# A change to a kernel

A Trainium2 kernel in raw Bass. Each change is traced through the code before it is run; then its result is given, and at the end why.

## The inputs

The reference program's inputs, by name, type and shape:

~~~text
x: float32 [128, 128, 384]
adj: float32 [128, 128, 128]
L0_gnn_Wl: float32 [2, 384, 384]
L0_gnn_bl: float32 [2, 384]
L0_gnn_Ws: float32 [2, 384, 384]
L0_gnn_bs: float32 [2, 384]
L0_gnn_Wr: float32 [2, 384, 384]
L0_gnn_br: float32 [2, 384]
L0_gnn_ln_w: float32 [2, 384]
L0_gnn_ln_b: float32 [2, 384]
L0_ffn_enc_w: float32 [384, 64]
L0_ffn_enc_b: float32 [64]
L0_ffn_sw_w: float32 [64, 8]
L0_ffn_sw_b: float32 [8]
L0_ffn_w1: float32 [8, 384, 64]
L0_ffn_b1: float32 [8, 64]
L0_ffn_w2: float32 [8, 64, 384]
L0_ffn_b2: float32 [8, 384]
~~~

## The kernel

This version passes the check below. Parts that the changes do not touch are left out, as marked.

~~~python
from contextlib import ExitStack
import numpy as np
import concourse.bass as bass
from concourse import mybir
F32 = mybir.dt.float32
F32R = mybir.dt.float32r
I32 = mybir.dt.int32
U32 = mybir.dt.uint32
ALU = mybir.AluOpType
ACT = mybir.ActivationFunctionType
AX_X = mybir.AxisListType.X
P = 128
# ... lines 13 to 18 left out
def build(nc, x, adj, Wl, bl, Ws, bs, Wr, br, ln_w, ln_b,
          enc_w, enc_b, sw_w, sw_b, w1, b1, w2, b2, out):
    B, S, D = x.shape
    L = Wl.shape[0]
    C = D // P
    E, _, R = w1.shape
# ... lines 25 to 32 left out
    BATCH = 4
# ... lines 34 to 38 left out
    with ctx:
        def sb(name, shape, dt=F32, where=ctx):
            return where.enter_context(nc.sbuf_tensor(name, shape, dt))
        def sem(name):
            return ctx.enter_context(nc.semaphore(name))
# ... lines 44 to 46 left out
        bank = [ctx.enter_context(nc.psum_tensor(f"bank{k}", [P, 512], F32)) for k in range(8)]
# ... lines 48 to 62 left out
        route_done, route_w_made, route_made = sem("route_done"), sem("route_w_made"), sem("route_made")
        w2_cleared, w2_high_made, w2_spare_made, w2_low_made = map(sem, (
# ... lines 65 to 67 left out
        ids_made, pads_cleared, row_consts = sem("ids_made"), sem("pads_cleared"), sem("row_consts")
        ends_done, ends_ready, tiles_ready = sem("ends_done"), sem("ends_ready"), sem("tiles_ready")
        gnn_ctx = ExitStack()
        with gnn_ctx:
# ... lines 72 to 103 left out
            bn = ring_sb(2, "bn", [P, 6])
            mv = ring_sb(2, "mv", [P, 2])
# ... lines 106 to 112 stand in the diff
            enc_in = sb("enc_in", [P, C, R], F32, gnn_ctx)
            encT = sb("encT", [R, C, P], F32, gnn_ctx)
# ... lines 115 to 121 left out
            earlier = sb("earlier", [P, P], F32, gnn_ctx)
            minus_half = sb("minus_half", [P, 1], F32, gnn_ctx)
            route_w = sb("route_w", [P, C, E], F32, gnn_ctx)
# ... lines 125 to 145 left out
            x_loaded = [sem(f"x_loaded{k}") for k in range(2)]
            xres_loaded = sem("xres_loaded")
# ... lines 148 to 154 stand in the diff
            carried, first_added, second_added, third_added, counts_ready = map(sem, (
                "carried", "first_added", "second_added", "third_added", "counts_ready"))
            places_done, placed_done, dest_done, ids_done, ids_moved, dest_ready = map(sem, (
                "places_done", "placed_done", "dest_done", "ids_done", "ids_moved", "dest_ready"))
# ... lines 159 to 163 left out
            hT_done, hT_ready, hThi_ready, hTlo_ready = map(sem, ("hT_done", "hT_ready", "hThi_ready", "hTlo_ready"))
            scores_done, max_done, negmax_ready, exp_done = map(sem, ("scores_done", "max_done", "negmax_ready", "exp_done"))
            delta_ready, own_ready, deltaT_done, deltaThi_ready, deltaTlo_ready = map(sem, (
                "delta_ready", "own_ready", "deltaT_done", "deltaThi_ready", "deltaTlo_ready"))
            uphi_ready, downhi_ready, uplo_ready, downlo_ready = map(sem, (
                "uphi_ready", "downhi_ready", "uplo_ready", "downlo_ready"))
            denom_done, denomsq_done = map(sem, ("denom_done", "denomsq_done"))
            opened = sem("opened")
            selfseed_ready, leftseed_ready, rightseed_ready = map(sem, ("selfseed_ready", "leftseed_ready", "rightseed_ready"))
            self_done, left_done, right_done, ctx_done = map(sem, ("self_done", "left_done", "right_done", "ctx_done"))
            selfterm_ready, lefthi_ready, leftlo_ready, righthi_ready, rightlo_ready = map(sem, (
                "selfterm_ready", "lefthi_ready", "leftlo_ready", "righthi_ready", "rightlo_ready"))
            bn_done, stats_done, eps_added, scale_ready, centred, tail_done, relu_done = map(sem, (
                "bn_done", "stats_done", "eps_added", "scale_ready", "centred", "tail_done", "relu_done"))
            x1_ready = sem("x1_ready")
            hT_bank, turned_bank, score_bank = bank[0], bank[1], bank[7]
            left_bank, right_bank, self_bank = bank[2], bank[3], bank[4]
            ctx_banks = (bank[5], bank[6])
# ... lines 182 to 188 stand in the diff
            weight_banks = (bank[4], bank[5], bank[6])
            LAG = 2
            UNITS = L * B
# ... lines 192 to 194 left out
            TURN_LAG, LOGIT_LAG, CHOICE_LAG, PLACE_LAG, SCATTER_LAG = LAG + 2, LAG + 3, LAG + 4, LAG + 5, LAG + 6
            def place(s, l):
                if l == 0:
                    return s if isinstance(s, int) and s < LAG else s * 2 - LAG
                return s + B if isinstance(s, int) and s + LAG >= B else s * 2 + (LAG + 1)
            def known(s, l, key):
                return None if isinstance(s, int) and not 0 <= s < B else (s, l, key)
# ... lines 202 to 207 left out
            def second(i, key, half):
                if isinstance(i, int) and i < LAG:
# ... lines 210 to 214 left out
            def slots(i, key):
                for half in range(2):
                    u, w, v = around(i, key, half)
                    if u or (isinstance(i, int) and i == B + LAG and half == 0):
# ... lines 219 to 221 left out
            def number(u, half):
                n = place(u[0], u[1])
                return n, n % 2 if isinstance(n, int) else half
            def later(n):
                return not isinstance(n, int) or n > 0
# ... lines 227 to 236 left out
            def batch_end(i, key, lag):
                s = sample(i, key, lag)
                return s if s and s[1] % BATCH == BATCH - 1 else None
# ... lines 240 to 249 left out
            def after(s, batches):
                return not isinstance(s, int) or s >= batches * BATCH
# ... lines 252 to 260 left out
            with nc.Block() as block:
# ... lines 262 to 323 left out
                def _(pe):
                    def turn_h(v, n):
# ... lines 326 to 330 left out
                        if later(n):
                            pe.wait_ge(hThi_ready, n)
                        rows = h0 if l == 0 else h1[key % 2]
                        for c in range(C):
                            last = pe.transpose(hT_bank[:, c * P:(c + 1) * P], rows[:, c * P:(c + 1) * P], ident[:])
                        last.then_inc(hT_done, 1)
                    def scores(n):
# ... lines 338 to 340 left out
                        for c in range(C):
                            hc = hT[:, c * P:(c + 1) * P]
                            last = pe.matmul(score_bank[:, SCORES], hc, hc, start=(c == 0), stop=(c == C - 1))
                        last.then_inc(scores_done, 1)
                    def project(o, l, m, k):
                        for c in range(C):
                            hi, lo = hT_hi[k][:, c * P:(c + 1) * P], hT_lo[k][:, c * P:(c + 1) * P]
                            w_hi, w_lo = wT_hi[:, l, m, c, :], wT_lo[:, l, m, c, :]
                            pe.matmul(o, hi, w_hi, start=False, stop=False, skip_group_check=True)
                            pe.matmul(o, hi, w_lo, start=False, stop=False, skip_group_check=True)
                            last = pe.matmul(o, lo, w_hi, start=False, stop=(c == C - 1), skip_group_check=True)
                        return last
                    def project_self(u, n, k):
                        pe.wait_ge(hThi_ready, n + 1)
# ... lines 355 to 363 left out
                    def turn_delta(n):
                        pe.wait_ge(delta_ready, n + 1)
                        if isinstance(n, int) and n == 1:
                            pe.wait_ge(route_made, 1)
                        if later(n):
                            pe.wait_ge(deltaTlo_ready, n)
                        pe.transpose(turned_bank[:, TURNED], delta[:], ident[:]).then_inc(deltaT_done, 1)
                    def aggregate(n, k):
# ... lines 372 to 377 left out
                        pe.matmul(o, up_hi, left_hi[:], start=False, stop=False, skip_group_check=True)
                        pe.matmul(o, up_hi, left_lo[:], start=False, stop=False, skip_group_check=True)
                        pe.wait_ge(rightlo_ready, n + 1)
                        pe.wait_ge(downhi_ready, n + 1)
                        pe.matmul(o, down_hi, right_hi[:], start=False, stop=False, skip_group_check=True)
                        pe.matmul(o, down_hi, right_lo[:], start=False, stop=False, skip_group_check=True)
                        pe.wait_ge(uplo_ready, n + 1)
                        pe.matmul(o, up_lo, left_hi[:], start=False, stop=False, skip_group_check=True)
                        pe.wait_ge(downlo_ready, n + 1)
                        pe.matmul(o, down_lo, right_hi[:], start=False, stop=True, skip_group_check=True
                                  ).then_inc(ctx_done, 1)
                    def turn_x1_first(s, k, n):
# ... lines 390 to 418 stand in the diff
                        pe.wait_ge(one_hot_ready, s + 1)
                        if after(s, 1):
                            pe.wait_ge(placed_done, s + 1 - BATCH)
# ... lines 422 to 425 left out
                    def make_router():
                        pe.wait_ge(const_in, 16 * CONST_LOADS)
                        for c in range(C):
                            last = pe.transpose(setup_bank[0:R, c * P:(c + 1) * P], enc_in[:, c, :], ident[:])
                        last.then_inc(encT_done, 1)
# ... lines 431 to 436 left out
                    def turn_weights(l):
                        pe.wait_ge(wt_in[l], 16 * 3)
                        for m in range(3):
                            for dc in range(C):
# ... lines 441 to 443 left out
                                for oc in range(C):
                                    last = pe.transpose(weight_banks[n % 3][:, oc * P:(oc + 1) * P],
                                                        stage[:, m, l, oc, dc * P:(dc + 1) * P], ident[:])
                                last.then_inc(wT_done, 1)
                    def open_banks():
# ... lines 449 to 451 left out
                        for b in (left_bank, right_bank, self_bank, *ctx_banks):
                            last = pe.matmul(b[:, 0:D], ident_r[:], wT_hi[:, 0, 0, 0, :], start=True, stop=True)
                        last.then_inc(opened, 1)
                    def step(i, key):
                        for half, u, _, v, t in slots(i, key):
# ... lines 457 to 460 left out
                                project_right(u, n, odd)
# ... lines 462 to 473 stand in the diff
                                turn_h(t, n + 2)
                            if turning:
                                turn_x1_last(*turning, n + 2 if t else UNITS)
# ... lines 477 to 481 left out
                            if u and isinstance(i, int) and i == 0:
# ... lines 483 to 494 left out
                    pe.wait_ge(placed_done, B)
# ... lines 496 to 498 left out
                def _(act):
                    def exponentials(n, odd):
                        act.wait_ge(negmax_ready, n + 1)
                        act.activation(score_bank[:, EXPO], score_bank[:, SCORES], ACT.Exp, bias=neg_max[odd][:, 0:1],
                                       scale=float(D) ** -0.5, accum_out=exp_sum[odd][:, 0:1]).then_inc(exp_done, 1)
                    def seed_left(u, n):
                        if later(n):
                            act.wait_ge(leftlo_ready, n)
                            act.wait_ge(lefthi_ready, n)
                        act.copy(left_bank[:, 0:D], bias_rep[0][:, u[1], :]).then_inc(leftseed_ready, 1)
                    def seed_right(u, n):
                        if later(n):
                            act.wait_ge(rightlo_ready, n)
                            act.wait_ge(righthi_ready, n)
                        act.copy(right_bank[:, 0:D], bias_rep[2][:, u[1], :]).then_inc(rightseed_ready, 1)
                    def seed_self(u, n):
                        if later(n):
                            act.wait_ge(selfterm_ready, n)
                        act.copy(self_bank[:, 0:D], bias_rep[1][:, u[1], :]).then_inc(selfseed_ready, 1)
                    def self_term(n, odd):
                        act.wait_ge(self_done, n + 1)
                        act.wait_ge(own_ready, n + 1)
                        if not isinstance(n, int) or n > 1:
# ... lines 522 to 524 left out
                    def normalise_x(s, k):
                        act.wait_ge(ln1_scale_ready, s + 1)
                        if later(s):
# ... lines 528 to 530 left out
                    def high_left(n):
                        act.wait_ge(left_done, n + 1)
                        if later(n):
                            act.wait_ge(ctx_done, n)
                        act.copy(left_hi[:], left_bank[:, 0:D]).then_inc(lefthi_ready, 1)
                    def high_right(n):
                        act.wait_ge(right_done, n + 1)
                        act.copy(right_hi[:], right_bank[:, 0:D]).then_inc(righthi_ready, 1)
                    def high_deltaT(n):
                        act.wait_ge(deltaT_done, n + 1)
# ... lines 541 to 566 stand in the diff
                            act.wait_ge(odds_sum_done, s + 1 - BATCH)
                        act.activation(odds[:].rearrange("p t e -> p (t e)"), below[:].rearrange("p t e -> p (t e)"),
                                       ACT.Exp, scale=-1.0).then_inc(odds_ready, BATCH)
                    def split_w2(e, copy):
                        if copy == 0:
# ... lines 572 to 574 left out
                            act.copy(w2_spare_top[e % 2][R:P, :], w2_top[R:P, e, :].bitcast(F32)).then_inc(w2_spare_made, 1)
                        elif copy == 1:
                            act.copy(w2_spare_bottom[e % 2][R:P, :], w2_bottom[R:P, e, :].bitcast(F32)
                                     ).then_inc(w2_spare_made, 1)
                        elif copy == 2:
                            act.copy(w2_top[0:R, e, :], w2_top[0:R, e, :].bitcast(F32))
                        else:
                            act.wait_ge(w2_spare_made, 2 * (e + 1))
                            act.copy(w2_bottom[0:LOW, e, :], w2_bottom[0:LOW, e, :].bitcast(F32)).then_inc(w2_high_made, 1)
                    def high_weights(l):
                        for m in range(3):
                            for dc in range(C):
                                n = (l * 3 + m) * C + dc
                                act.wait_ge(wT_done, n + 1)
                                act.copy(wT_hi[:, l, m, dc, :], weight_banks[n % 3][:, 0:D]).then_inc(wT_hi_made, 1)
                    def step(i, key):
                        for half, u, _, v, t in slots(i, key):
                            n = passed(i)
                            finished = half == 1 and sample(i, key, LAG + 1)
                            turned_over = half == 0 and sample(i, key, LOGIT_LAG)
                            compared = half == 0 and batch_end(i, key, CHOICE_LAG)
                            if u:
                                n, odd = number(u, half)
                                exponentials(n, odd)
                                seed_left(u, n)
                                seed_right(u, n)
# ... lines 601 to 607 stand in the diff
                                seed_self(v, n + 1)
                            if w2_turn(i, half):
# ... lines 610 to 613 left out
                                relu(finished[0])
                            if u:
# ... lines 616 to 622 stand in the diff
                    act.dma_start(sw_in[:], sw_w).then_inc(const_in, 16)
# ... lines 624 to 635 stand in the diff
                @block.vector
                def _(dve):
                    def x_stats(s, k):
                        dve.wait_ge(x_loaded[k], 8 * (s - k) + 16)
                        if later(s):
                            dve.wait_ge(ln1_stats_done, s)
                        dve.bn_stats(ln1_bn[:], x_in[k][:]).then_inc(ln1_bn_done, 1)
                    def x_moments(s):
                        dve.wait_ge(ln1_bn_done, s + 1)
                        if later(s):
                            dve.wait_ge(ln1_scale_ready, s)
                        dve.nop(nofuse=True)
                        dve.bn_aggr(ln1_mv[:], ln1_bn[:]).then_inc(ln1_stats_done, 1)
                    def row_maximum(n, odd):
                        dve.wait_ge(scores_done, n + 1)
                        dve.tensor_reduce(row_max[odd][:], score_bank[:, SCORES], AX_X, ALU.max).then_inc(max_done, 1)
# ... lines 652 to 654 left out
                    def masked_sums(u, n, odd):
# ... lines 656 to 658 left out
                        if later(n):
                            dve.wait_ge(deltaT_done, n)
                        if not isinstance(n, int) or n > 1:
                            dve.wait_ge(denom_done, n - 1)
                            dve.wait_ge(selfterm_ready, n - 1)
                        dve.tensor_tensor_reduce(delta[:], score_bank[:, EXPO], adj_in[key % ADJS][:], 1.0, 0.0,
# ... lines 665 to 668 left out
                    def denominator(n, odd):
                        dve.wait_ge(delta_ready, n + 1)
                        if not isinstance(n, int) or n > 1:
# ... lines 672 to 682 left out
                    def centre(w, n, odd):
                        dve.wait_ge(stats_done, n + 1)
                        o = ctx_banks[odd][:, 0:D]
                        dve.scalar_tensor_tensor(o, o, mv[odd][:, 0:1], gamma[:, w[1], :],
                                                 ALU.subtract, ALU.mult).then_inc(centred, 1)
                    def scale_shift(w, n, odd):
# ... lines 689 to 695 left out
                        else:
                            if later(s):
# ... lines 698 to 701 left out
                    def low_left(n):
                        dve.wait_ge(lefthi_ready, n + 1)
                        dve.tensor_tensor(left_lo[:], left_bank[:, 0:D], left_hi[:].bitcast(F32), ALU.subtract
                                          ).then_inc(leftlo_ready, 1)
                    def low_right(n):
                        dve.wait_ge(righthi_ready, n + 1)
                        dve.tensor_tensor(right_lo[:], right_bank[:, 0:D], right_hi[:].bitcast(F32), ALU.subtract
                                          ).then_inc(rightlo_ready, 1)
                    def low_deltaT(n):
                        dve.wait_ge(deltaThi_ready, n + 1)
                        if later(n):
                            dve.wait_ge(downlo_ready, n)
                        dve.tensor_tensor(turned_lo[:], turned_bank[:, TURNED], turned_hi[:].bitcast(F32),
                                          ALU.subtract).then_inc(deltaTlo_ready, 1)
                    def residual(s, k):
                        dve.wait_ge(relu_done, s + 1)
                        dve.wait_ge(xres_loaded, 16 * (s + 1))
                        if not isinstance(s, int) or s >= RING:
                            dve.wait_ge(scattered[k], 16 // RING * (s - k))
                        dve.tensor_tensor(rows[:, k, 0:D], tail_out[:], x_res[:], ALU.add).then_inc(x1_ready, 1)
                    def low_weights(l):
                        for m in range(3):
                            for dc in range(C):
                                n = (l * 3 + m) * C + dc
                                dve.wait_ge(wT_hi_made, n + 1)
                                dve.tensor_tensor(wT_lo[:, l, m, dc, :], weight_banks[n % 3][:, 0:D],
                                                  wT_hi[:, l, m, dc, :].bitcast(F32),
                                                  ALU.subtract).then_inc(wT_lo_made, 1)
                    def x1_stats(s, k):
                        dve.wait_ge(x1_ready, s + 1)
                        if later(s):
                            dve.wait_ge(x1_stats_done, s)
                        dve.bn_stats(x1_bn[:], rows[:, k, 0:D]).then_inc(x1_bn_done, 1)
                        dve.wait_ge(x1_bn_done, s + 1)
                        if later(s):
# ... lines 737 to 745 stand in the diff
                        dve.tensor_tensor(neg_logits[:], logits_of.rearrange("p (t e) -> p t e", e=E),
                                          rows[:, first:first + BATCH, SCALE].unsqueeze(2).broadcast_to([P, BATCH, E]),
                                          ALU.mult).then_inc(logits_read, BATCH)
                        dve.wait_ge(logits_read, s + 1)
                        dve.tensor_tensor(neg_logits[:], neg_logits[:],
                                          route_nb[:].unsqueeze(1).broadcast_to([P, BATCH, E]), ALU.add
                                          ).then_inc(neg_ready, BATCH)
                    def compare_logits(s):
                        dve.wait_ge(neg_ready, s + 1)
                        dve.tensor_reduce(lowest[:], neg_logits[:], AX_X, ALU.min).then_inc(lowest_done, BATCH)
                        dve.wait_ge(lowest_done, s + 1)
                        if after(s, 1):
                            dve.wait_ge(odds_ready, s + 1 - BATCH)
                            dve.wait_ge(key_done, s + 1 - BATCH)
                        dve.tensor_tensor(below[:], neg_logits[:], lowest[:].unsqueeze(2).broadcast_to([P, BATCH, E]),
                                          ALU.subtract).then_inc(below_ready, BATCH)
                    def weigh(s, k):
# ... lines 763 to 766 left out
                        if after(s, 1):
# ... lines 768 to 773 left out
                    def choose(s):
# ... lines 775 to 777 left out
                        if after(s, 1):
# ... lines 779 to 782 left out
                    def read_places(s):
                        dve.wait_ge(places_done, s + 1)
                        if after(s, 1):
                            dve.wait_ge(dest_done, s + 1 - BATCH)
                        dve.tensor_tensor(placed[:], places_of.rearrange("p (t e) -> p t e", e=E), one_hot[:], ALU.mult
                                          ).then_inc(placed_done, BATCH)
# ... lines 789 to 796 left out
                    def destinations(s, k):
                        first = k - (BATCH - 1)
                        dve.wait_ge(ids_done, s + 1)
                        dve.wait_ge(placed_done, s + 1)
# ... lines 801 to 805 left out
                    def low_w2(e, part):
                        dve.wait_ge(w2_high_made, e + 1)
                        if part == 0:
                            dve.tensor_tensor(w2_top[R:P, e, :], w2_top[R:P, e, :].bitcast(F32),
                                              w2_spare_top[e % 2][R:P, :].bitcast(F32), ALU.subtract
                                              ).then_inc(w2_low_made, 1)
                        else:
                            dve.tensor_tensor(w2_bottom[LOW:P, e, :], w2_bottom[LOW:P, e, :].bitcast(F32),
                                              w2_spare_bottom[e % 2][LOW:P, :].bitcast(F32), ALU.subtract
                                              ).then_inc(w2_low_made, 1)
                    def tile_table():
# ... lines 817 to 820 left out
                        dve.tensor_tensor(o["held"][:], ends_of[0:1, :], o["bases"][:], ALU.subtract).then_inc(table, 1)
# ... lines 822 to 850 left out
                        dve.wait_ge(table, 12)
                        dve.tensor_scalar(tile_row[:], o["row"][:], float(TAIL), None, ALU.min).then_inc(tiles_ready, 1)
# ... lines 853 to 858 stand in the diff
                        dve.wait_ge(ident_made, 1)
                        dve.tensor_copy(ident_r[:], ident[:]).then_inc(ident_r_made, 1)
                    def centre_encoder():
# ... lines 862 to 867 left out
                        dve.tensor_scalar(encT[:], turned_enc.rearrange("r (c p) -> r c p", c=C), enc_mean[:, 0:1], None,
                                          ALU.subtract).then_inc(encT_made, 1)
                    def router():
                        dve.wait_ge(route_done, 1)
                        by_chunk = route_parts[:, 0:C * E].rearrange("p (c e) -> p c e", c=C)
                        dve.tensor_scalar(route_w[:], by_chunk, -1.0, None, ALU.mult).then_inc(route_w_made, 1)
# ... lines 874 to 887 stand in the diff
                            counted = half == 1 and batch_end(i, key, PLACE_LAG)
                            if half == 0 and isinstance(i, int) and i < LAG:
                                x_stats(i + 2, key % 2)
                                x_moments(i + 2)
# ... lines 892 to 897 stand in the diff
                                denominator(n, odd)
                            if w:
# ... lines 900 to 903 left out
                            if half == 0 and known(i + 2, 0, key + 2) and not (isinstance(i, int) and i < LAG):
# ... lines 905 to 910 left out
                            if w2_turn_before(i, half):
# ... lines 912 to 930 stand in the diff
                                choose(chosen[0])
# ... lines 932 to 943 left out
                    def first_steps(i, key):
                        step(i, key)
                        if isinstance(i, int) and i == 0:
# ... lines 947 to 955 left out
                def _(pool):
                    def split_hT(n, odd):
                        pool.wait_ge(hThi_ready, n + 1)
                        if not isinstance(n, int) or n > 1:
                            pool.wait_ge(right_done, n - 1)
                        pool.tensor_tensor(hT_lo[odd][:], hT[:], hT_hi[odd][:].bitcast(F32), ALU.subtract
                                           ).then_inc(hTlo_ready, 1)
                    def x1_scale(s, k):
                        pool.wait_ge(x1_stats_done, s + 1)
                        if later(s):
                            pool.wait_ge(x1_rstd_done, s)
                        pool.nop(nofuse=True)
# ... lines 968 to 1004 left out
                    def cut_high(n):
                        pool.wait_ge(deltaThi_ready, n + 1)
# ... lines 1007 to 1009 left out
                        pool.affine_select(out=deltaT_hi[:, 0:P], in_=turned_hi[:], compare_op=ALU.is_gt, fill=0.0,
                                           base=0, pattern=[[-1, P]], channel_multiplier=1).then_inc(uphi_ready, 1)
                        pool.affine_select(out=deltaT_hi[:, P:2 * P], in_=turned_hi[:], compare_op=ALU.is_gt, fill=0.0,
                                           base=0, pattern=[[1, P]], channel_multiplier=-1).then_inc(downhi_ready, 1)
                    def cut_low(n):
                        pool.wait_ge(deltaTlo_ready, n + 1)
                        pool.nop(nofuse=True)
                        pool.affine_select(out=deltaT_lo[:, 0:P], in_=turned_lo[:], compare_op=ALU.is_gt, fill=0.0,
                                           base=0, pattern=[[-1, P]], channel_multiplier=1).then_inc(uplo_ready, 1)
                        pool.affine_select(out=deltaT_lo[:, P:2 * P], in_=turned_lo[:], compare_op=ALU.is_gt, fill=0.0,
                                           base=0, pattern=[[1, P]], channel_multiplier=-1).then_inc(downlo_ready, 1)
# ... lines 1021 to 1037 left out
                    def x_scale(s):
# ... lines 1039 to 1048 left out
                        pool.nop(nofuse=True)
                        pool.tensor_scalar(ln1_shift[:], ln1_mv[:, 0:1], ln1_scale[:, 0:1], -1.0,
                                           ALU.mult, ALU.mult).then_inc(ln1_scale_ready, 1)
                    def step(i, key):
                        for half, u, w, _, t in slots(i, key):
                            if half == 0 and isinstance(i, int) and i < LAG:
# ... lines 1055 to 1061 left out
                            chosen = half == 0 and batch_end(i, key, PLACE_LAG)
# ... lines 1063 to 1069 left out
                            if half == 0 and known(i + 2, 0, key + 2) and not (isinstance(i, int) and i < LAG):
# ... lines 1071 to 1078 left out
                    pool.nop(nofuse=True)
                    pool.affine_select(out=ident[:], in_=ident[:], compare_op=ALU.not_equal, fill=1.0,
                                       base=0, pattern=[[-1, P]], channel_multiplier=1).then_inc(ident_made, 1)
                    x_scale(0)
                    split_hT(0, 0)
                    x_scale(1)
# ... lines 1085 to 1090 stand in the diff
                    pool.iota(ids[:], pattern=[[P, BATCH]], base=0, channel_multiplier=1,
                              allow_small_or_imprecise_dtypes=True).then_inc(ids_made, 1)
                    pool.wait_ge(pads_cleared, 1)
                    pool.iota(pads[:].bitcast(I32)[:, :, ID], pattern=[[1, T]], base=TOKENS, channel_multiplier=T
                              ).then_inc(pads_made, 1)
                    for name, pattern in (("starts", [[0, E], [TILE, TILES_OF]]), ("numbers", [[1, TILES], [0, E]]),
                                          ("bases", [[CAP, E]]), ("lower", [[1, E], [-1, E]])):
                        pool.iota(one_row[name][:], pattern=pattern, base=0, channel_multiplier=0,
                                  allow_small_or_imprecise_dtypes=True).then_inc(row_consts, 1)
                    pool.wait_ge(row_consts, 4)
                    pool.nop(nofuse=True)
# ... lines 1102 to 1105 left out
        with ffn_ctx:
# ... lines 1107 to 1121 left out
            n2_act_ready, n2_dve_ready, turned, first_copied, last_copied = map(sem, (
                "n2_act_ready", "n2_dve_ready", "turned", "first_copied", "last_copied"))
            w1_picked, b1_picked, hidden_done, gelu_ready, gelu_top_ready, gelu_bottom_ready = map(sem, (
# ... lines 1125 to 1142 left out
            with nc.Block() as block:
# ... lines 1144 to 1164 left out
                def _(pe):
                    def turn(j, k):
# ... lines 1167 to 1172 left out
                        for c in range(C):
                            o = first[:, c * TILE:(c + 1) * TILE] if c < 2 else last_bank[:, 0:TILE]
                            for t in range(T):
                                last = pe.transpose(o[:, t * P:(t + 1) * P],
                                                    n2_rows[k % 2][:, t, c * P:(c + 1) * P], ident[:])
                        last.then_inc(turned, 1)
                    def hidden(j, k):
# ... lines 1180 to 1185 left out
                        for c in range(C):
                            last = pe.matmul(o, w1_pick[k % 2][:, c, :, :].rearrange("p h r -> p (h r)"),
                                             n2T[k % 2][:, c, :], start=(c == 0), stop=(c == C - 1))
                        last.then_inc(hidden_done, 1)
# ... lines 1190 to 1212 left out
                def _(act):
# ... lines 1214 to 1220 left out
                    def pick_w1(j, k):
# ... lines 1222 to 1229 left out
                        act.copy(b1_pick[k % 2][:], b1_col[:, bass.ds(e, 1)]).then_inc(b1_picked, 1)
# ... lines 1231 to 1340 left out
~~~

## The check

Each version is built for the chip and then run in the instruction-level simulator with its race detector on. The run must end, and the outputs must be finite and agree with the reference within bounds. A version can fail by a data race, a semaphore race, a deadlock, NaN or inf, wrong values, a read of memory that it has not written, or a refusal by the build. The simulator fills memory that was never written with NaN and refuses most reads of bytes that still belong to an earlier tile.

## Change 1, to the kernel above

~~~diff
--- before.py
+++ after.py
@@ -106,7 +106,10 @@
             rows = sb("rows", [P, RING, WORDS], F32, gnn_ctx)
             row_words = rows[:].bitcast(I32)
             pads = sb("pads", [P, T, WORDS], F32, gnn_ctx)
-            x1T = sb("x1T", [P, D], F32, gnn_ctx)
+            x1T_hi, x1T_lo = (sb(n, [P, D], F32R, gnn_ctx) for n in ("x1T_hi", "x1T_lo"))
+            route_pair = sb("route_pair", [P, C, 2 * E], F32R, gnn_ctx)
+            logit_rows = sb("logit_rows", [P, P], F32, gnn_ctx)
+            pair_sums = sb("pair_sums", [P, BATCH, E], F32, gnn_ctx)
             x1_bn = sb("x1_bn", [P, 6], F32, gnn_ctx)
             x1_mv = sb("x1_mv", [P, 2], F32, gnn_ctx)
             x1_t = sb("x1_t", [P, 1], F32, gnn_ctx)
@@ -148,7 +151,9 @@
             adj_loaded = [sem(f"adj_loaded{k}") for k in range(ADJS)]
             x1_bn_done, x1_stats_done, x1_eps_added, x1_rstd_done, x1_scale_ready = map(sem, (
                 "x1_bn_done", "x1_stats_done", "x1_eps_added", "x1_rstd_done", "x1_scale_ready"))
-            x1T_done, x1T_ready, logits_done, logits_read = map(sem, ("x1T_done", "x1T_ready", "logits_done", "logits_read"))
+            x1T_done, x1Thi_ready, x1Tlo_ready, logits_done, rows_taken, logits_turned, logits_read = map(sem, (
+                "x1T_done", "x1Thi_ready", "x1Tlo_ready", "logits_done", "rows_taken", "logits_turned", "logits_read"))
+            sums_built = sem("sums_built")
             neg_ready, lowest_done, below_ready, odds_ready, odds_sum_done, prob_ready = map(sem, (
                 "neg_ready", "lowest_done", "below_ready", "odds_ready", "odds_sum_done", "prob_ready"))
             key_done, best_done, one_hot_ready = map(sem, ("key_done", "best_done", "one_hot_ready"))
@@ -182,7 +187,9 @@
             setup_bank = bank[1]
             SCORES, EXPO, TURNED = slice(0, P), slice(P, 2 * P), slice(0, P)
             TURNED_X1, TURNED_X1_LAST = slice(2 * P, 4 * P), slice(3 * P, 4 * P)
-            logits_of = score_bank[:, 2 * P:2 * P + BATCH * E]
+            PART = P // BATCH
+            logit_rows_of = hT_bank[0:2 * E, TURNED_X1_LAST]
+            logits_of = turned_bank[:, P:P + BATCH * E]
             places_of = score_bank[:, 2 * P + BATCH * E:2 * P + 2 * BATCH * E]
             ends_of = score_bank[:, 2 * P + 2 * BATCH * E:2 * P + 2 * BATCH * E + E]
             route_parts = setup_bank[:, C * P:C * P + (C + 1) * E]
@@ -390,29 +397,38 @@
                         pe.wait_ge(x1_ready, s + 1)
                         pe.wait_ge(deltaTlo_ready, n)
                         if later(s):
-                            pe.wait_ge(x1T_ready, s)
+                            pe.wait_ge(x1Tlo_ready, s)
                         for c in range(2):
                             pe.transpose(turned_bank[:, (2 + c) * P:(3 + c) * P], rows[:, k, c * P:(c + 1) * P], ident[:])
                     def turn_x1_last(s, k, n):
                         pe.wait_ge(hThi_ready, n)
+                        if later(s):
+                            pe.wait_ge(rows_taken, s)
                         pe.transpose(hT_bank[:, TURNED_X1_LAST], rows[:, k, 2 * P:3 * P], ident[:]).then_inc(x1T_done, 1)
                     def score_bank_free(n, u):
                         if u or n == UNITS:
                             pe.wait_ge(delta_ready, n + 1 if u else n)
                         else:
                             pe.wait_ge(exp_done, n + 1)
-                    def logits(s, k, n, u):
-                        pe.wait_ge(x1T_ready, s + 1)
-                        score_bank_free(n, u)
-                        if not u:
-                            pe.wait_ge(placed_done, (s - PLACE_LAG + LOGIT_LAG) // BATCH * BATCH)
-                        if not isinstance(s, int) or s >= BATCH:
-                            pe.wait_ge(logits_read, s - k % BATCH)
-                        o = logits_of[:, k % BATCH * E:(k % BATCH + 1) * E]
+                    def logits(s, k, n):
+                        pe.wait_ge(x1Thi_ready, s + 1)
+                        pe.wait_ge(x1Tlo_ready, s + 1)
+                        pe.wait_ge(hThi_ready, n)
                         for c in range(C):
-                            last = pe.matmul(o, x1T[:, c * P:(c + 1) * P], route_w[:, c, :],
-                                             start=(c == 0), stop=(c == C - 1))
+                            pe.matmul(logit_rows_of, route_pair[:, c, :], x1T_hi[:, c * P:(c + 1) * P],
+                                      start=(c == 0), stop=False, skip_group_check=True)
+                        for c in range(C):
+                            last = pe.matmul(logit_rows_of[0:E, :], route_pair[:, c, 0:E], x1T_lo[:, c * P:(c + 1) * P],
+                                             start=False, stop=(c == C - 1), skip_group_check=True)
                         last.then_inc(logits_done, 1)
+                    def turn_logits(s, k, n):
+                        pe.wait_ge(rows_taken, s + 1)
+                        pe.wait_ge(sums_built, 3)
+                        pe.wait_ge(deltaTlo_ready, n)
+                        if after(s, 1):
+                            pe.wait_ge(logits_read, s + 1 - BATCH)
+                        pe.matmul(logits_of, logit_rows[:], pair_sums[:].rearrange("p t e -> p (t e)"),
+                                  start=True, stop=True).then_inc(logits_turned, BATCH)
                     def places(s, k, n, u):
                         score_bank_free(n, u)
                         pe.wait_ge(counts_ready, s + 1)
@@ -462,12 +478,15 @@
                             turning = half == 1 and sample(i, key, TURN_LAG)
                             routed = half == 0 and sample(i, key, LOGIT_LAG)
                             counted = half == 1 and batch_end(i, key, PLACE_LAG)
+                            scored = half == 1 and batch_end(i, key, LOGIT_LAG)
                             if routed:
-                                logits(*routed, n, u)
+                                logits(*routed, n + 2 if t else UNITS)
                             if counted:
                                 places(*counted, n, u)
                             if turning:
                                 turn_x1_first(*turning, n)
+                            if scored:
+                                turn_logits(*scored, n)
                             if u:
                                 turn_delta(n)
                             if t:
@@ -541,26 +560,36 @@
                         if later(n):
                             act.wait_ge(downhi_ready, n)
                         act.copy(turned_hi[:], turned_bank[:, TURNED]).then_inc(deltaThi_ready, 1)
-                    def copy_hT(n, odd, l):
+                    def take_logits(s, k):
+                        act.wait_ge(logits_done, s + 1)
+                        if after(s, 1):
+                            act.wait_ge(logits_turned, s - k % BATCH)
+                        else:
+                            act.wait_ge(pads_cleared, 2)
+                        act.copy(logit_rows[k % BATCH * PART:k % BATCH * PART + 2 * E, :], logit_rows_of
+                                 ).then_inc(rows_taken, 1)
+                    def copy_hT(n, odd, l, routed):
                         kind = (ACT.Copy, ACT.Relu)[l]
                         act.wait_ge(hT_done, n + 1)
                         if later(n):
                             act.wait_ge(scores_done, n)
                             act.wait_ge(hTlo_ready, n)
                         act.activation(hT[:], hT_bank[:, 0:D], kind).then_inc(hT_ready, 1)
+                        if routed:
+                            take_logits(*routed)
                         if not isinstance(n, int) or n > 1:
                             act.wait_ge(right_done, n - 1)
                         act.activation(hT_hi[odd][:], hT_bank[:, 0:D], kind).then_inc(hThi_ready, 1)
                     def relu(s):
                         act.wait_ge(tail_done, place(s, 1) + 1)
                         act.activation(tail_out[:], tail_out[:], ACT.Relu).then_inc(relu_done, 1)
-                    def copy_x1T(s, n):
+                    def high_x1T(s, n):
                         act.wait_ge(x1T_done, s + 1)
                         act.wait_ge(deltaTlo_ready, n)
                         if later(s):
                             act.wait_ge(logits_done, s)
-                        act.copy(x1T[:, 2 * P:3 * P], hT_bank[:, TURNED_X1_LAST])
-                        act.copy(x1T[:, 0:2 * P], turned_bank[:, TURNED_X1]).then_inc(x1T_ready, 1)
+                        act.copy(x1T_hi[:, 2 * P:3 * P], hT_bank[:, TURNED_X1_LAST])
+                        act.copy(x1T_hi[:, 0:2 * P], turned_bank[:, TURNED_X1]).then_inc(x1Thi_ready, 1)
                     def route_odds(s):
                         act.wait_ge(below_ready, s + 1)
                         if after(s, 1):
@@ -601,7 +630,7 @@
                                 if half == (0 if isinstance(i, int) and i < LAG else 1) and known(i + 2, 0, key + 2):
                                     normalise_x(i + 2, key % 2)
                             if turned_over:
-                                copy_x1T(turned_over[0], n)
+                                high_x1T(turned_over[0], n)
                             if u:
                                 self_term(n, odd)
                             if v:
@@ -616,7 +645,9 @@
                                 high_right(n)
                                 high_deltaT(n)
                             if t:
-                                copy_hT(n + 2, odd, t[1])
+                                copy_hT(n + 2, odd, t[1], turned_over)
+                            elif turned_over:
+                                take_logits(*turned_over)
                             if compared:
                                 route_odds(compared[0])
                     act.dma_start(enc_in[:], enc_w.rearrange("(c p) r -> p c r", p=P)).then_inc(const_in, 16)
@@ -624,12 +655,12 @@
                     act.dma_start(encb_col[:], enc_b.rearrange("(r a) -> r a", a=1)).then_inc(const_in, 16)
                     act.dma_start(swb_all[:], sw_b.partition_broadcast(P)).then_inc(const_in, 16)
                     normalise_x(0, 0)
-                    copy_hT(0, 0, 0)
+                    copy_hT(0, 0, 0, None)
                     normalise_x(1, 1)
                     for l in range(L):
                         high_weights(l)
                     act.wait_ge(opened, 1)
-                    copy_hT(1, 1, 0)
+                    copy_hT(1, 1, 0, None)
                     act.wait_ge(bias_loaded, 16 * BIAS_LOADS)
                     seed_self((0, 0, 0), 0)
                     steps(act, step)
@@ -737,9 +768,15 @@
                             dve.wait_ge(x1_scale_ready, s)
                         dve.nop(nofuse=True)
                         dve.bn_aggr(x1_mv[:], x1_bn[:]).then_inc(x1_stats_done, 1)
+                    def low_x1T(s):
+                        dve.wait_ge(x1Thi_ready, s + 1)
+                        dve.tensor_tensor(x1T_lo[:, 2 * P:3 * P], hT_bank[:, TURNED_X1_LAST],
+                                          x1T_hi[:, 2 * P:3 * P].bitcast(F32), ALU.subtract)
+                        dve.tensor_tensor(x1T_lo[:, 0:2 * P], turned_bank[:, TURNED_X1],
+                                          x1T_hi[:, 0:2 * P].bitcast(F32), ALU.subtract).then_inc(x1Tlo_ready, 1)
                     def read_logits(s, k):
                         first = k - (BATCH - 1)
-                        dve.wait_ge(logits_done, s + 1)
+                        dve.wait_ge(logits_turned, s + 1)
                         dve.wait_ge(x1_rstd_done, s + 1)
                         if after(s, 1):
                             dve.wait_ge(below_ready, s + 1 - BATCH)
@@ -853,6 +890,7 @@
                     def constants():
                         dve.memset(w2_bottom[R:P, :, :].bitcast(F32), 0.0).then_inc(w2_cleared, 1)
                         dve.memset(pads[:], 0.0).then_inc(pads_cleared, 1)
+                        dve.memset(logit_rows[:], 0.0).then_inc(pads_cleared, 1)
                         dve.memset(ones[:], 1.0).then_inc(filled, 1)
                         for e in range(E):
                             dve.memset(counts[1][:, BATCH, e:e + 1], float(e * (CAP // P))).then_inc(filled, 1)
@@ -874,14 +912,17 @@
                         dve.tensor_tensor(route_nb[:], route_parts[:, C * E:(C + 1) * E], swb_all[:], ALU.add
                                           ).then_inc(route_w_made, 1)
                         dve.wait_ge(route_w_made, 2)
+                        dve.tensor_copy(route_pair[:, :, 0:E], route_w[:]).then_inc(route_w_made, 1)
+                        dve.wait_ge(route_w_made, 3)
+                        dve.tensor_tensor(route_pair[:, :, E:2 * E], route_w[:], route_pair[:, :, 0:E].bitcast(F32),
+                                          ALU.subtract)
                         dve.tensor_scalar(route_nb[:], route_nb[:], -1.0, None, ALU.mult).then_inc(route_made, 1)
                     def step(i, key):
                         for half, u, w, v, _ in slots(i, key):
                             finished = half == 1 and sample(i, key, LAG + 1)
                             measured = half == 1 and sample(i, key, TURN_LAG)
                             routed = half == 0 and sample(i, key, LOGIT_LAG)
-                            scored = half == 0 and batch_end(i, key, LOGIT_LAG)
-                            known_logits = half == 1 and batch_end(i, key, LOGIT_LAG)
+                            scored = half == 1 and batch_end(i, key, LOGIT_LAG)
                             weighed = half == 0 and batch_end(i, key, CHOICE_LAG)
                             chosen = half == 1 and batch_end(i, key, CHOICE_LAG)
                             numbered = half == 0 and batch_end(i, key, PLACE_LAG)
@@ -892,6 +933,8 @@
                             if u:
                                 n, odd = number(u, half)
                                 masked_sums(u, n, odd)
+                            if routed:
+                                low_x1T(routed[0])
                             if w:
                                 ctx_stats(*number(w, 1 - half))
                             if u:
@@ -912,19 +955,18 @@
                                 low_w2(*w2_turn_before(i, half))
                             if u:
                                 low_right(n)
+                            if scored:
+                                read_logits(*scored)
+                            if u:
                                 low_deltaT(n)
-                            if routed and not u:
-                                dve.wait_ge(logits_done, routed[0] + 1)
                             if v:
                                 dve.wait_ge(scores_done, n + 2)
-                            if scored:
-                                read_logits(*scored)
                             if counted:
                                 read_places(counted[0])
                             if v:
                                 row_maximum(n + 1, 1 - odd)
-                            if known_logits:
-                                compare_logits(known_logits[0])
+                            if scored:
+                                compare_logits(scored[0])
                             if weighed:
                                 weigh(*weighed)
                             if chosen:
@@ -1085,6 +1127,16 @@
                     split_hT(1, 1)
                     for e in range(E):
                         pool.memset(rank[:, e:e + 1], float(E - e))
+                    pool.memset(pair_sums[:], 0.0).then_inc(sums_built, 1)
+                    pool.wait_ge(sums_built, 1)
+                    pool.nop(nofuse=True)
+                    for part in range(2):
+                        if part == 1:
+                            pool.wait_ge(sums_built, 2)
+                            pool.nop(nofuse=True)
+                        pool.affine_select(out=pair_sums[:], in_=pair_sums[:], compare_op=ALU.not_equal, fill=1.0,
+                                           base=-E * part, pattern=[[-PART, BATCH], [-1, E]], channel_multiplier=1
+                                           ).then_inc(sums_built, 1)
                     pool.wait_ge(filled, 1)
                     pool.affine_select(out=earlier[:], in_=ones[:], compare_op=ALU.is_gt, fill=0.0,
                                        base=0, pattern=[[1, P]], channel_multiplier=-1)
~~~

### Trace

1. Hunks in order.
- Buffers: `x1T` becomes `x1T_hi`, `x1T_lo` (F32R [P,D]). New are `route_pair` [P,C,2E] F32R, `logit_rows` [P,P] and `pair_sums` [P,BATCH,E].
- Semaphores: `x1Thi_ready`, `x1Tlo_ready`, `rows_taken`, `logits_turned`, `sums_built`.
- PSUM: `logit_rows_of` is `hT_bank[0:2E, 384:512]`. `logits_of` moves from the score bank to `turned_bank[:, 128:128+4E]`.
- PE: `turn_x1_first` and `turn_x1_last` get new waits, `logits` is rewritten, `turn_logits` is added in half 1.
- ACT: `take_logits` stands inside `copy_hT` or, without `t`, in the `elif` in its place; `copy_x1T` becomes `high_x1T`.
- DVE: `low_x1T` is added, `read_logits` moves to half 1, `logit_rows` gets a memset, `router` builds `route_pair`.
- Pool: builds `pair_sums`.

2. Arithmetic. `PART` = 128/4 = 32. Sample slot k%4 writes rows 32j to 32j+2E-1, so the starts are 0, 32, 64, 96, and 2E must be at most 32. E is 8 by the shape of `L0_ffn_w1`, so 2E is 16. In the first E rows lie w_hi·x_hi plus w_hi·x_lo; in the next E rows w_lo·x_hi. `pair_sums` fills 1 where p - 32t - e - E·part = 0, for part 0 and 1. The product gives token by (t,e), the sum of both rows, in the order that `logits_of.rearrange("p (t e) -> p t e")` expects. The dropped lo·lo term is tiny, as in `project`. The values hold.

3. Written bits. The first matmul of `logits` has start=True with 2E columns, and clears the bits of `hT_bank` in the quadrant it writes. Does that damage a group? The bank otherwise holds only transposes, which do not accumulate. The second loop writes rows 0:E with start=False, whose bits the first loop set, so it adds. `turn_logits` uses start=True in `turned_bank`, again beside transposes only. Closed.

4. First contents. Rows 32j+2E and above of `logit_rows` come only from the memset. `take_logits` in the first batch waits `pads_cleared` >= 2, the memset's increment. Both increments come from DVE in its strict FIFO, so Pool's wait for 1 still means that `pads` is cleared. `pair_sums` is written by a memset and two selects, each waited on, and PE waits `sums_built` 3. `route_pair` high is copied after `route_w_made` 2 and read after 3. The low subtract has no increment, but the later `route_nb` operation on the same FIFO increments `route_made`, which PE awaits at n == 1, long before `logits(0)` at step 5. Closed for memory never written.

5. `x1T` buffers. High for s waits `logits_done` >= s, so PE has finished with both old halves. `low_x1T` waits `x1Thi_ready` s+1, which carries that order to DVE. `logits` waits both halves. Its two DVE subtracts carry one increment on the second. Closed.

6. `hT_bank`, a middle step i, half 0, unit n. PE `logits` waits `hThi_ready` n+2, so copies to n+1 are over, and `x1Tlo_ready`, so DVE has read columns 384:512. Then `turn_h(n+2)` writes columns 0:384. ACT reads these after `hT_done`, then runs `take_logits`, then the high copy with `hThi_ready`. The next `turn_h(n+3)` waits `hThi_ready` n+3, which is after `take_logits` on ACT. The next `turn_x1_last(s+1)` waits `rows_taken` s+1. In the tail, without t, the `elif` branch takes the rows and the same wait guards them. Closed.

7. `logit_rows` reuse. For s = 4..7, `take_logits` waits `logits_turned` 4; `turn_logits(3)` adds 4. For s = 8 it waits 8. `turn_logits` at s = 3 waits `rows_taken` 4. This assumes that k and s agree modulo 4, which `read_logits`' `first = k - (BATCH - 1)` needs as well. Closed.

8. Deadlock. At half 0 PE waits for `low_x1T`, behind `masked_sums(n)`, which needs `exp_done` from scores issued a unit earlier, and behind `high_x1T`. ACT reaches that after `exponentials` and the seeds; it waits `deltaTlo_ready` n, from DVE's previous unit. `ctx_stats` and `self_term` come afterwards. At half 1 `turn_logits` needs `take_logits` from half 0, whose `logits_done` PE gave before `turn_h`. `read_logits` then waits `logits_turned`, and `low_deltaT(n)` comes after it, while PE's `turn_logits` waits only `deltaTlo_ready` n, the previous unit. No cycle in the printed lines. The PE lines 457 to 460 and 477 to 494 are partly unseen.

9. Removed waits. `logits` no longer touches the score bank, so its `score_bank_free` and `placed_done` waits have no object. DVE still waits `scores_done` n+2 before `read_places`, and `places` keeps its own guards. The `routed and not u` wait on DVE guarded the same bank. Closed.

10. `turned_bank`. Overwriting: `turn_logits` for the next batch waits `logits_read`. `turn_x1_first` waits `deltaTlo_ready` n; `low_deltaT` stands after `read_logits` on DVE, so the old read is over. In the tail the last batch is read at step B+4, where no further `high_x1T` follows; batch B-5 is read at step B, where u still exists. Byte overlap is absent: 0:128, 128:128+4E, 256:512.

11. Bank sharing in `turned_bank`. After `turn_logits`, PE goes on to `turn_delta(n)` in the same bank, and ACT runs `high_deltaT(n)`, while DVE may be in `read_logits`. What orders them? `read_logits` stands behind `low_right(n)`, which waits `righthi_ready` n+1. ACT's `high_right(n)` follows `high_left(n)`, which waits `ctx_done` n. Whether that implies `turn_delta(n)` is over depends on where `aggregate(n-1)` stands, in lines left out. ACT's `high_deltaT` starts right after `high_right`, and DVE first spends a whole 384-column `low_right`, about (120+384)/0.96 = 525 ns, against roughly (172+128)/1.2 = 250 ns for the ACT copy. If `deltaT` is already turned, the two reads do not meet in time. No semaphore on the page orders them, and the Trainium skill's PSUM page says that two engines in one bank and quadrant collide, reads included. This stays open as a possible conflict.

12. A similar spacing in the printed code: `turn_h` raises `hT_done`, then `turn_x1_last` writes columns 384:512 while ACT may read 0:384 of that bank. Its wait `hThi_ready` n+2 does not cover copy n+2. This suggests that disjoint columns need not be reported, but does not prove step 11 safe.

13. Operands. ACT and DVE write F32R tiles in SBUF; each matmul pairs F32R with F32R or F32 with F32. Each DVE subtract has at most one PSUM input. Pool touches SBUF only. `logit_rows_of` starts at partition 0. Growth is 1536+512 bytes plus 40E bytes per partition (24E for `route_pair`, 16E for `pair_sums`); the total cannot be formed.

14. Weighing. Values, first contents, reuse and progress all close. The riskiest new access is DVE's read of `logits_of` beside the delta traffic. Its bytes are closed by `pe.wait_ge(logits_read, s + 1 - BATCH)` and by `logits_turned`; its bank is only separated by time. The forecast is a pass, with a bank conflict as the main alternative.

Verdict before the run: it passes the check (chance of passing: 70 in 100).

### Result

The version failed with a data race.

~~~text
PsumBankConflict: PSUM bank conflict (core 0): DVE READ(bank1) and the earlier PE WRITE(bank1) both use PSUM bank 1, partitions 0-31, and nothing orders them: the earlier instruction is PE instruction #742 and engine DVE is only synchronized with PE instructions through #741.
Prior Instruction I-2140 :  PE Matmult wait:S[deltaTlo_ready]>=15 out=[dt.float32@bank1_set:[[512, 128], [1, 128]]] in=[dt.float32@ident_set:[[128, 128], [1, 128]], dt.float32@delta_set:[[128, 128], [1, 128]]] start_tensor_calc=True stop_tensor_calc=True is_transpose=True tile_size=(128, 128) tile_position=(0, 0)  update:S[deltaT_done]++1
Current Instruction I-16351 : DVE TensorTensor out=[dt.float32@neg_logits_set:[[32, 128], [1, 32]]] in=[dt.float32@bank1_set+128:[[512, 128], [1, 32]], dt.float32@rows_set+384:[[3104, 128], [388, 4], [0, 8]]] op=AluOpType.mult  update:S[logits_read]+=4
~~~

## Trying a fix

Step 11 found this. PE #742, waiting `deltaTlo_ready` >= 15, is `turn_delta(15)`; DVE's `read_logits` knows PE only through #741, `turn_logits`. Bank 1 needs DVE after that transpose and after ACT's `high_deltaT`; `deltaThi_ready` n+1 covers both, and `low_deltaT` still follows the read.

~~~diff
--- before.py
+++ after.py
@@ -957,4 +957,6 @@
                                 low_right(n)
                             if scored:
+                                if u:
+                                    dve.wait_ge(deltaThi_ready, n + 1)
                                 read_logits(*scored)
                             if u:
~~~

The wait puts both the PE transpose and the ACT copy before the DVE read; the next `turn_delta` still waits for `low_deltaT`, behind it. `low_deltaT` already awaited the same count, and nothing on the printed path to `high_deltaT(n)` needs this batch's `logits_read`, so no cycle arises. The last batch has no unit and skips the wait. The risk is a second fault hidden so far, in bank 0, in the tail, or in the values. Chance of passing: 80 in 100.

The patched version passed the check.

The run confirms that the wait on `deltaThi_ready` removes the reported conflict without a deadlock; the patched version was not run on a chip. It cures the fault, and the overlap of `read_logits` with `turn_delta(n)` and `high_deltaT(n)` that it gives up is one that the bank rule forbids. That the last batch has no unit rests partly on left-out lines of `slots`. A wait for `logits_read` in `turn_delta` is another place, but was not tried.

## Why change 1 failed

The message reports a PE write and a DVE read of bank 1, partitions 0-31, at disjoint columns, with nothing to order them. By the Trainium skill's PSUM page, a TensorE write and a VectorE read in one bank and quadrant at once raise `PSUM_COLLISION`, even at disjoint columns, and the reader mostly gets wrong data. Before the change `logits_of` lay in the score bank, away from the delta traffic. A chip would be harmed whenever the two overlap in time; not run.

The trace in hindsight. Step 11 reached the place and the right rule and left the conflict open; step 14 then forecast a pass although "its bank is only separated by time". A duration is no order. Step 11 took ACT's `high_deltaT` read as the main partner and left PE's write to unseen lines, though the printed PE step shows `turn_delta(n)` behind `turn_logits`. No printed semaphore ordered the ACT read against DVE's either; no run reported that pair, and the patched version's wait orders it too.

Step 12 was false in suggesting that "disjoint columns need not be reported": the message reports exactly such a pair. Its `hT_bank` example shows no tolerance, since lines that may order that pair are left out.

Step 10 tested bytes ("Byte overlap is absent") and reuse, not the bank. Step 9's `scores_done` wait holds only under `if v`. The 70 percent forecast did not follow from a conflict that stayed open.

To carry over. When a change moves a result into another PSUM bank, list every engine's access to that bank and quadrant around each new access, whatever the columns. For each one by another engine, find the semaphores that order it before or after the new access. A wait on one PE instruction says nothing of the PE instructions issued after it: either the wait must cover them, or they must wait for the new access.
